# A change to a kernel

A Trainium2 kernel in raw Bass. Each change is traced through the code before it is run; then its result is given, and at the end why.

## The inputs

From the reference program:

~~~python
kernel_name = 'mk_seq_postln_d2_jaxref_r4_19a700'
~~~

The reference program's inputs, by name, type and shape:

~~~text
L0_attn_x: float32 [4, 2048, 256]
L0_attn_Wqkvg: float32 [1024, 256]
L0_attn_bqkvg: float32 [1024]
L0_attn_wave_frequency: float32 [16]
L0_attn_wave_damping: float32 [16]
L0_attn_wave_phase: float32 [16]
L0_attn_field_coupling: float32 [16, 16]
L0_attn_Wout: float32 [256, 256]
L0_attn_bout: float32 [256]
L0_ffn_sim_matrix: float32 [256, 16]
L0_ffn_gates: float32 [16]
L0_ffn_q_proj: float32 [16, 256, 64]
L0_ffn_k_proj: float32 [16, 256, 64]
L0_ffn_v_proj: float32 [16, 256, 64]
L0_ffn_o_proj: float32 [16, 64, 256]
L1_attn_W_in: float32 [256, 1024]
L1_attn_conv_w: float32 [512, 1, 4]
L1_attn_conv_b: float32 [512]
L1_attn_W_x: float32 [512, 32]
L1_attn_W_dt: float32 [512, 512]
L1_attn_b_dt: float32 [512]
L1_attn_A_log: float32 [16]
L1_attn_D: float32 [512]
L1_attn_W_out: float32 [512, 256]
L1_ffn_router_indices: int32 [512, 2]
L1_ffn_routing_weights: float32 [512, 8]
L1_ffn_gate_up_proj: float32 [8, 256, 512]
L1_ffn_gate_up_proj_bias: float32 [8, 512]
L1_ffn_down_proj: float32 [8, 256, 256]
L1_ffn_down_proj_bias: float32 [8, 256]
~~~

## The kernel

This version passes the check below. Parts that the changes do not touch are left out, as marked.

~~~python
import math
from contextlib import ExitStack
import concourse.bass as bass
from concourse import mybir
F32 = mybir.dt.float32
F32R = mybir.dt.float32r
BF16 = mybir.dt.bfloat16
I32 = mybir.dt.int32
ALU = mybir.AluOpType
ACT = mybir.ActivationFunctionType
AX = mybir.AxisListType
P = 128
BATCH, SEQ, D = 4, 2048, 256
TILES = SEQ // P
CHUNK = 512
CHUNKS = SEQ // CHUNK
# ... lines 17 to 19 left out
LAST = FIELD - 2
EXPERTS, EHD = 16, 64
QKV = 3 * EHD
# ... lines 23 to 27 left out
HALF = SEQ // 2
def build_program(nc, t, out):
    kpad = nc.dram_tensor("kernel_rows", (HEADS, 640), F32).ap()
    x2_dram = nc.dram_tensor("x_after_layer0", (BATCH, SEQ, D), F32).ap()
    x2T_dram = nc.dram_tensor("xT_after_layer0", (BATCH, D, SEQ), F32).ap()
    bc_dram = nc.dram_tensor("bc_rows", (2 * STATE, SEQ), F32).ap()
    top = ExitStack()
    with top:
        def tile(stack, name, shape, dt=F32):
            return stack.enter_context(nc.sbuf_tensor(name, shape, dt))
        sems = {}
        def sem(name):
            if name not in sems:
                sems[name] = top.enter_context(nc.semaphore(name))
            return sems[name]
# ... lines 43 to 47 left out
        def bank(i, n=1):
            return PS[:, i * CHUNK:(i + n) * CHUNK]
# ... lines 50 to 121 left out
def layer0(nc, t, out, top, tile, sem, sems, clear, bank, ident, ones, half_pow, layer_norm, kpad, x2_dram,
           x2T_dram):
    with ExitStack() as L:
# ... lines 125 to 127 left out
        wo = [tile(L, "wo_" + part, [P, EXPERTS * EHD // P, D], F32R) for part in ("hi", "lo")]
# ... lines 129 to 137 left out
        xT = tile(L, "xT", [P, KC, SEQ])
        with ExitStack() as s:
# ... lines 140 to 155 left out
            wo_in = tile(s, "wo_in", [P, EXPERTS * EHD // P, D])
# ... lines 157 to 308 left out
def wave_branch(nc, t, b, s, tile, sem, bank, ident, tok, xT, wqkvg, bq, bg_half, bout, wout, toep, cct,
                layer_norm):
    qg = tile(s, "qg", [P, KC, SEQ])
# ... lines 312 to 321 left out
    with nc.Block() as block:
# ... lines 323 to 358 left out
        def _(dve):
# ... lines 360 to 364 left out
            for u, (c, n) in enumerate(units):
                w, at = u % 2, slice(n * CHUNK, (n + 1) * CHUNK)
# ... lines 367 to 371 left out
                dve.scalar_tensor_tensor(qg[:, c, at], tmp[:, w, 4, :], 1.0, qf[:, 0, :], ALU.add, ALU.mult)
# ... lines 373 to 384 left out
                    reverse(c, FIELD // P - 1)
    tr, trc, cv, cvc, fcr = (sem(n) for n in ("dep_tr", "dep_copied", "conv_ready", "conv_copied", "field_ready"))
    wd, mm, su = sem("wave_done"), sem("wout_ready"), sem("wout_used")
    ln1 = layer_norm("ln1", s, tok, xT)
    with nc.Block() as block:
        @block.tensor
        def _(pe):
            for sc in range(4):
                for c in range(KC):
                    last = pe.transpose(bank(sc)[:, c * P:(c + 1) * P], conv[:, c, sc * P:(sc + 1) * P], ident[:, :])
                last.then_inc(tr, 1)
            pe.wait_ge(trc, 4)
            for c in range(KC):
                steps = [(0, 0)] + [(e, sc) for sc in range(1, 4) for e in range(2)] + [(1, 0)]
                for q, (e, sc) in enumerate(steps):
                    for j in range(4):
                        h = c * 8 + 2 * j + e
                        last = pe.matmul(bank(4 + c)[32 * j:32 * j + 32, sc * P:FIELD], dpad[:, sc, h, :],
                                         toep[:, h, 0:FIELD - sc * P], start=(q == 0), stop=(q == len(steps) - 1),
                                         tile_position=(0, 32 * j))
                last.then_inc(cv, 1)
            pe.wait_ge(cvc, KC)
            for m in range(KC):
                for k in range(KC):
                    last = pe.matmul(bank(6 + m), cct[:, k, m * P:(m + 1) * P], conv[:, k, :],
                                     start=(k == 0), stop=(k == KC - 1))
                last.then_inc(fcr, 1)
            for i in range(TILES):
                pe.wait_ge(wd, i // 4 + 1)
                if i >= 6:
                    pe.wait_ge(su, i - 5)
                for k in range(KC):
                    last = pe.matmul(bank(i % 6)[:, 0:D],
                                     qg[:, k, i * P:(i + 1) * P], wout[:, k, :], start=(k == 0), stop=(k == KC - 1))
                last.then_inc(mm, 1)
                if i in (10, 14):
                    ln1.transpose(pe, (i - 10) // 4)
            ln1.transpose(pe, 2)
            ln1.transpose(pe, 3)
        @block.scalar
        def _(act):
            for c in range(KC):
                act.wait_ge(cv, c + 1)
                act.activation(conv[:, c, :], bank(4 + c), ACT.Copy).then_inc(cvc, 1)
            for g in range(TILES // 4):
                ln1.copy(act, g)
        @block.gpsimd
        def _(pool):
            for g in range(TILES // 4):
                ln1.root(pool, g)
        @block.vector
        def _(dve):
            for sc in range(4):
                dve.wait_ge(tr, sc + 1)
                src = bank(sc)[:, 0:D].rearrange("p (j e d) -> p j e d", e=2, d=HD)
                dst = dpad[:, sc, :, :].rearrange("p (j e) c -> p j e c", e=2)
                dve.tensor_copy(dst[:, :, 0, 0:HD], src[:, :, 0, :])
                dve.tensor_copy(dst[:, :, 1, HD:2 * HD], src[:, :, 1, :]).then_inc(trc, 1)
            for m in range(KC):
                dve.wait_ge(fcr, m + 1)
                dve.tensor_copy(lastg[:, m:m + 1], bank(6 + m)[:, LAST:LAST + 1])
                dve.tensor_tensor(qg[:, m, 0:LAST + 1], qg[:, m, 0:LAST + 1], bank(6 + m)[:, 0:LAST + 1], ALU.mult)
            dve.drain()
            for n in range(CHUNKS):
                at = slice(max(LAST + 1, n * CHUNK), (n + 1) * CHUNK)
                for m in range(KC):
                    op = dve.tensor_scalar(qg[:, m, at], qg[:, m, at], lastg[:, m:m + 1], None, ALU.mult)
                op.then_inc(wd, 1)
            for g in range(TILES // 4):
                for i in range(4 * g, 4 * g + 4):
                    dve.wait_ge(mm, i + 1)
                    dve.tensor_tensor(tok[:, i, :], tok[:, i, :], bank(i % 6)[:, 0:D], ALU.add).then_inc(su, 1)
                ln1.statistics(dve, g)
                if g:
                    ln1.scale(dve, g - 1)
            ln1.scale(dve, TILES // 4 - 1)
def head_mixture(nc, t, b, s, tile, sem, bank, ident, half_pow, tok, xT, wmoh, wo, simn, gate_sig, causal, ident_bf,
                 layer_norm, x2_dram, x2T_dram):
    rw = tile(s, "rw", [P, TILES, EXPERTS])
    attn = tile(s, "attn", [P, TILES, EHD])
# ... lines 465 to 471 stand in the diff
        top8 = tile(g, "top8", [P, TILES, 8])
        best = tile(g, "best", [P, TILES])
        ss, rs = tile(g, "ss", [P, TILES]), tile(g, "rs", [P, TILES])
        sq = tile(g, "sq", [P, 2, D])
        sr, sp_, lr, le, lx = (sem(n) for n in ("norm_sums", "norm_root", "logits_mm", "logits", "logits_exp"))
        with nc.Block() as block:
            @block.tensor
            def _(pe):
                for i in range(TILES):
                    for k in range(KC):
                        last = pe.matmul(bank(0, 4)[:, i * P:(i + 1) * P], xT[:, k, i * P:(i + 1) * P],
                                         simn[:, k, :], start=(k == 0), stop=(k == KC - 1))
                last.then_inc(lr, 1)
            @block.scalar
            def _(act):
                for i in range(TILES):
                    if i >= 2:
                        act.wait_ge(sr, i - 1)
                    act.activation(sq[:, i % 2, :], tok[:, i, :], ACT.Square, accum_out=ss[:, i:i + 1])\
                       .then_inc(sr, 1)
                act.wait_ge(le, 1)
                act.activation(ex[:, :, :], lg[:, :, :], ACT.Exp).then_inc(lx, 1)
            @block.gpsimd
            def _(pool):
                pool.wait_ge(sr, TILES)
                pool.tensor_tensor(rs[:, :], ss[:, :], half_pow[:, :], ALU.pow).then_inc(sp_, 1)
            @block.vector
            def _(dve):
                def wide(a):
                    return a.unsqueeze(2).broadcast_to([P, TILES, EXPERTS])
                dve.wait_ge(sp_, 1)
                dve.tensor_scalar(rs[:, :], rs[:, :], 1e-12, None, ALU.max)
                dve.drain()
                dve.reciprocal(rs[:, :], rs[:, :])
                dve.drain()
                dve.wait_ge(lr, 1)
                dve.tensor_tensor(lg[:, :, :], bank(0, 4).rearrange("p (i e) -> p i e", e=P)[:, :, 0:EXPERTS],
                                  wide(rs[:, :]), ALU.mult)
                dve.drain()
                dve.tensor_tensor(lg[:, :, :], lg[:, :, :],
                                  gate_sig[:, :].unsqueeze(1).broadcast_to([P, TILES, EXPERTS]), ALU.subtract)\
                   .then_inc(le, 1)
                dve.drain()
                for i in range(TILES):
                    dve.max(top8[:, i, :], lg[:, i, :])
                dve.drain()
                dve.tensor_copy(best[:, :], top8[:, :, 0])
                dve.drain()
                dve.memset(top8[:, :, 2:8], -3e38)
                dve.drain()
                for i in range(TILES):
                    dve.match_replace(rep[:, i, :], top8[:, i, :], lg[:, i, :], 1e30)
                dve.drain()
                dve.tensor_scalar(fb[:, :, :], rep[:, :, :], 1e29, None, ALU.is_gt)
                dve.tensor_scalar(best[:, :], best[:, :], 0.0, None, ALU.is_le)
                dve.drain()
                dve.tensor_tensor(fb[:, :, :], fb[:, :, :], wide(best[:, :]), ALU.mult)
                dve.wait_ge(lx, 1)
                dve.scalar_tensor_tensor(ex[:, :, :], lg[:, :, :], 0.0, ex[:, :, :], ALU.is_gt, ALU.mult)
                dve.drain()
                dve.tensor_tensor(ex[:, :, :], ex[:, :, :], fb[:, :, :], ALU.add)
                dve.drain()
                dve.tensor_reduce(ss[:, :], ex[:, :, :], AX.X, ALU.add)
                dve.drain()
                dve.reciprocal(ss[:, :], ss[:, :])
                dve.drain()
                dve.tensor_tensor(rw[:, :, :], ex[:, :, :], wide(ss[:, :]), ALU.mult)
    with ExitStack() as g:
# ... lines 540 to 545 stand in the diff
            "slab_ready", "weighed_by_act", "slab_used", "acc_used", "qk_ready", "qk_tr", "qk_hi_ready", "qk_lo_ready",
            "x_hi_ready", "x_lo_ready"))
        def expert_slab(e):
            return ((e + 1) * QKV - 1) // CHUNK
        def expert(e):
            return bank(0, SLABS)[:, e * QKV:(e + 1) * QKV]
        with nc.Block() as block:
            @block.gpsimd
            def _(pool):
                pool.memset(v[:, :, EHD:P], 0.0)
                for i in range(TILES):
                    pool.wait_ge(hi, i + 1)
                    if i >= 2:
# ... lines 559 to 564 stand in the diff
                    pe.wait_ge(qr, i + 1)
                    if i >= 2:
                        pe.wait_ge(ql, i - 1)
                    for w in range(2):
                        last = pe.transpose(bank(6 + i % 2)[:, w * P:(w + 1) * P],
                                            qk[:, i % 2, w, :, :].rearrange("p r d -> p (r d)"), ident[:, :])
                    last.then_inc(qt, 1)
                passes = [(x, part, k) for x, part in ((xhi, 0), (xhi, 1), (xlo, 0)) for k in range(KC)]
                for i in range(TILES):
                    pe.wait_ge(lo, i + 1)
                    for j in range(SLABS):
                        if i and j < 2:
                            pe.wait_ge(pa, 4 * (i - 1) + 3 + j)
                        if i and j:
                            pe.wait_ge(pu, (SLABS - 1) * (i - 1) + j)
                        for q, (x, part, k) in enumerate(passes):
                            last = pe.matmul(bank(j), x[:, i % 2, k, :],
                                             wmoh[part][:, k, j * CHUNK:(j + 1) * CHUNK],
                                             start=(q == 0), stop=(q == len(passes) - 1))
                        last.then_inc(pr, 1)
                    if i:
                        flip(i - 1)
                flip(TILES - 1)
            @block.vector
            def _(dve):
# ... lines 590 to 598 stand in the diff
                        if e == 4 or expert_slab(e) > expert_slab(e - 1):
                            dve.wait_ge(pr, SLABS * i + expert_slab(e) + 1)
                        if e == 4:
                            dve.wait_ge(pa, 4 * i + 4)
                        if e % 4 == 0:
                            dve.drain()
                        op = dve.scalar_tensor_tensor(acc[:, i % 2, e % 4, :], expert(e), rw[:, i, e:e + 1],
                                                      acc[:, i % 2, e % 4, :], ALU.mult, ALU.add)
                        done = (e + 1) * QKV // CHUNK - e * QKV // CHUNK
                        if done:
                            op.then_inc(pu, done)
                    dve.drain()
                    dve.tensor_tensor(acc2[:, :, :], acc[:, i % 2, 0:2, :], acc[:, i % 2, 2:4, :], ALU.add).then_inc(au, 1)
                    dve.drain()
                    if i >= 2:
                        dve.wait_ge(qt, i - 1)
                    dve.tensor_tensor(v[:, i, 0:EHD], acc2[:, 0, 2 * EHD:QKV], acc2[:, 1, 2 * EHD:QKV], ALU.add)
                    twice = [acc2[:, j, 0:2 * EHD].rearrange("p (w d) -> p w d", d=EHD).unsqueeze(2)
                             .broadcast_to([P, 2, 2, EHD]) for j in range(2)]
                    dve.tensor_tensor(qk[:, i % 2, :, :, :], twice[0], twice[1], ALU.add).then_inc(qr, 1)
                    if i >= 2:
                        low_parts(i - 2)
                low_parts(TILES - 2)
                low_parts(TILES - 1)
            @block.scalar
            def _(act):
                def round_x(i):
                    if i >= 2:
                        act.wait_ge(pr, SLABS * (i - 1))
                    act.activation(xhi[:, i % 2, :, :], xT[:, :, i * P:(i + 1) * P], ACT.Copy).then_inc(hi, 1)
                def weigh(i):
                    if i >= 2:
                        act.wait_ge(au, i - 1)
                    for e in range(4):
                        if e in (0, 2):
                            act.wait_ge(pr, SLABS * i + expert_slab(e) + 1)
                        act.activation(acc[:, i % 2, e, :], expert(e), ACT.Copy, scale=rw[:, i, e:e + 1]).then_inc(pa, 1)
                def round_qk(i):
                    act.wait_ge(qt, i + 1)
                    act.activation(q_parts[:, i * P:(i + 1) * P], bank(6 + i % 2)[:, 0:P], ACT.Copy)
                    act.activation(k_hi2[:, i * P:(i + 1) * P], bank(6 + i % 2)[:, P:2 * P], ACT.Copy)\
                       .then_inc(qc, 1)
                round_x(0)
                round_x(1)
                for i in range(TILES):
                    weigh(i)
                    if i + 2 < TILES:
                        round_x(i + 2)
                    if i:
                        round_qk(i - 1)
                round_qk(TILES - 1)
    with ExitStack() as g:
        prob = tile(g, "prob", [P, 2, SEQ])
        probT = tile(g, "probT", [P, 2, CHUNK])
        mx, den = tile(g, "mx", [P, TILES, CHUNKS]), tile(g, "den", [P, TILES, CHUNKS])
        mneg, dsum = tile(g, "mneg", [P, TILES]), tile(g, "dsum", [P, TILES])
        scale = 1.0 / math.sqrt(EHD)
        sr, mr, pr, tr, tc, pv, ou = (sem(n) for n in (
            "scores_ready", "max_ready", "probs_ready", "probs_tr", "probs_copied", "pv_done", "attn_used"))
        chunks = [(i, c, min(CHUNK, (i + 1) * P - c * CHUNK)) for i in range(TILES)
                  for c in range(-(-(i + 1) * P // CHUNK))]
        first = {i: min(n for n, x in enumerate(chunks) if x[0] == i) for i in range(TILES)}
        first[TILES] = len(chunks)
        with nc.Block() as block:
            @block.sync
            def _(sp):
                sp.dma_start(xT[:, :, :], t["xT"][(b + 1) % BATCH].rearrange("(k p) n -> p k n", p=P))\
                  .then_inc(sem("next_xT"), 16)
                sp.wait_ge(sem("next_xT"), 16)
            @block.tensor
            def _(pe):
                def scores(i):
                    tile_q = slice(i * P, (i + 1) * P)
                    for n in range(first[i], first[i + 1]):
                        _, c, keys = chunks[n]
                        if i and c < first[i] - first[i - 1]:
                            pe.wait_ge(pr, first[i - 1] + c + 1)
# ... lines 676 to 682 stand in the diff
                                             stop=True)
                        last.then_inc(sr, 1)
                def values(n):
                    i, c, keys = chunks[n]
                    pe.wait_ge(tc, n + 1)
                    if c == 0 and i >= 2:
                        pe.wait_ge(ou, i - 1)
                    for j in range(keys // P):
                        a = c * (CHUNK // P) + j
                        last = pe.matmul(bank(6 + i % 2)[:, 0:P], probT[:, n % 2, j * P:(j + 1) * P],
                                         v[:, a, :], start=(a == 0), stop=(a == i))
                    last.then_inc(pv, 1)
                scores(0)
                for i in range(TILES):
                    if i + 1 < TILES:
                        scores(i + 1)
                    for n in range(first[i], first[i + 1]):
                        _, c, keys = chunks[n]
                        pe.wait_ge(pr, n + 1)
                        if n >= 2:
                            pe.wait_ge(tc, n - 1)
                        for j in range(keys // P):
                            a = c * CHUNK + j * P
                            last = pe.transpose(bank(4 + n % 2)[:, j * P:(j + 1) * P], prob[:, i % 2, a:a + P],
                                                ident[:, :])
                        last.then_inc(tr, 1)
                        if n:
                            values(n - 1)
                values(len(chunks) - 1)
            @block.vector
            def _(dve):
                def maximum(i):
                    for n in range(first[i], first[i + 1]):
                        _, c, keys = chunks[n]
                        dve.wait_ge(sr, n + 1)
                        dve.reduce_max(mx[:, i, c:c + 1], bank(c)[:, 0:keys], axis=AX.X)
                    dve.drain()
                    top = mx[:, i, 0:1]
                    if first[i + 1] - first[i] > 1:
                        top = mneg[:, i:i + 1]
                        dve.reduce_max(top, mx[:, i, 0:first[i + 1] - first[i]], axis=AX.X)
                        dve.drain()
                    dve.tensor_scalar(mneg[:, i:i + 1], top, -scale, None, ALU.mult).then_inc(mr, 1)
                def result(i):
                    dve.wait_ge(pr, first[i + 1])
                    dve.reduce_sum(dsum[:, i:i + 1], den[:, i, 0:first[i + 1] - first[i]], axis=AX.X)
                    dve.drain()
                    dve.reciprocal(dsum[:, i:i + 1], dsum[:, i:i + 1])
                    dve.drain()
                    dve.wait_ge(pv, first[i + 1])
                    dve.tensor_scalar(attn[:, i, :], bank(6 + i % 2)[:, 0:EHD], dsum[:, i:i + 1], None, ALU.mult)\
                       .then_inc(ou, 1)
                maximum(0)
                for i in range(TILES):
                    if i + 1 < TILES:
                        maximum(i + 1)
                    for n in range(first[i], first[i + 1]):
                        keys = chunks[n][2]
                        dve.wait_ge(tr, n + 1)
                        if n >= 2:
                            dve.wait_ge(pv, n - 1)
                        dve.tensor_copy(probT[:, n % 2, 0:keys], bank(4 + n % 2)[:, 0:keys]).then_inc(tc, 1)
                        if i and n == first[i]:
                            result(i - 1)
                result(TILES - 1)
            @block.scalar
            def _(act):
                for i in range(TILES):
                    act.wait_ge(mr, i + 1)
                    for n in range(first[i], first[i + 1]):
                        _, c, keys = chunks[n]
                        act.activation(prob[:, i % 2, c * CHUNK:c * CHUNK + keys], bank(c)[:, 0:keys], ACT.Exp,
                                       bias=mneg[:, i:i + 1], scale=scale, accum_out=den[:, i, c:c + 1])\
                           .then_inc(pr, 1)
    heads.close()
    with ExitStack() as g:
        x2T = tile(g, "x2T_out", [P, KC, SEQ])
        mix = tile(g, "mix", [P, 2, EXPERTS, EHD])
        mix_hi, mix_lo = (tile(g, n, [P, 2, 8, P], F32R) for n in ("mix_hi", "mix_lo"))
        mr, tr, th, tc, yr, yu, st = (sem(n) for n in (
# ... lines 763 to 765 left out
        with nc.Block() as block:
# ... lines 767 to 778 left out
            def _(pool):
                for i in range(TILES):
                    if i >= 2:
                        pool.wait_ge(tr, 2 * i - 2)
                    pool.tensor_tensor(mix[:, i % 2, :, :],
                                       attn[:, i, :].unsqueeze(1).broadcast_to([P, EXPERTS, EHD]),
                                       rw[:, i, :].unsqueeze(2).broadcast_to([P, EXPERTS, EHD]), ALU.mult)\
# ... lines 786 to 856 left out
def layer1(nc, t, out, top, tile, sem, sems, clear, bank, ident, ones, layer_norm, x2_dram, x2T_dram, bc_dram):
    with ExitStack() as L:
        kept = tile(L, "kept", [P, MOE_TOK // P, D])
        with ExitStack() as W:
# ... lines 861 to 868 left out
            bc3 = tile(W, "bc3", [P, SEQ], BF16)
            tok = tile(W, "tok1", [P, TILES, D])
            xT = tile(W, "x2T", [P, KC, SEQ])
# ... lines 872 to 914 left out
def state_space(nc, b, s, tile, sem, bank, ident, tok, xT, w_in, w_dt, w_x, w_out, cw, cb, bdt, dskip, a_neg, pick, bc3,
                x2_dram, x2T_dram, bc_dram, kept, layer_norm, out):
    LATE = TILES // 2
    u = tile(s, "u", [P, KI, SEQ])
    dt = tile(s, "dt", [P, KI, SEQ])
    dtu = tile(s, "dtu", [P, KI, SEQ])
    with ExitStack() as g:
# ... lines 922 to 933 left out
        rest = dtu[0:2 * STATE, KI - 1, HALF:SEQ]
        bc_bank, dt_bank = [4, 6], [6, 4, 6, 4, 0, 2, 4, 6]
        with nc.Block() as block:
# ... lines 937 to 1040 left out
            def _(dve):
# ... lines 1042 to 1055 left out
                def split_bc(half):
                    at = slice(half * HALF, (half + 1) * HALF)
                    dve.wait_ge(bcc, half + 1)
                    dve.tensor_copy(bc3[0:32, at], bc[:, :])
                    dve.drain()
                    dve.tensor_tensor(rest, bc[:, :], bc3[0:32, at], ALU.subtract)
# ... lines 1062 to 1064 left out
                    dve.tensor_copy(bc3[32:64, at], mid[:, :])
                    dve.tensor_tensor(bc3[64:96, at], rest, mid[:, :], ALU.subtract).then_inc(bs, 1)
# ... lines 1067 to 1071 left out
                def softplus(v):
                    half, m = units[v]
                    at = slice(half * HALF, (half + 1) * HALF)
                    dve.wait_ge(ln, 2 * v + 2)
                    dve.scalar_tensor_tensor(dt[:, m, at], bank(dt_bank[v], 2), bdt[:, m:m + 1], dtu[:, m, at],
                                             ALU.add, ALU.max).then_inc(du, 1)
                    dve.drain()
                    dve.tensor_tensor(dtu[:, m, at], dt[:, m, at], u[:, m, at], ALU.mult)
# ... lines 1080 to 1102 left out
    with ExitStack() as g:
# ... lines 1104 to 1113 left out
        last = len(units) - 1
# ... lines 1115 to 1130 left out
        with nc.Block() as block:
            @block.tensor
            def _(pe):
                def spread(row, half, at, ready):
                    for j in range(2):
                        op = pe.matmul(bank(at + j), pick[:, row, :],
# ... lines 1137 to 1162 left out
            def _(sp):
# ... lines 1164 to 1168 left out
                for v, (r, n) in enumerate(units):
                    at = where(r)[2]
# ... lines 1171 to 1177 left out
                    sp.dma_start(c_sb[:, v % 3, :], bc_dram[N + n, at].partition_broadcast(P)).then_inc(cl[v % 3], 16)
            @block.scalar
            def _(act):
                def decay(v):
                    r, n = units[v]
                    m, _, at = where(r)
# ... lines 1184 to 1187 left out
                    act.activation(decay_at(v), dt[:, m, at], ACT.Exp, scale=a_neg[:, n:n + 1]).then_inc(dr, 1)
# ... lines 1189 to 1201 left out
            def _(pool):
                def times_u(v):
                    p = on_pool.index(v)
                    m, _, at = where(units[v][0])
                    pool.wait_ge(bl[p % 2], 16 * (p // 2 + 1))
                    pool.tensor_tensor(bu_at[p % 2], bu_at[p % 2], dtu[:, m, at], ALU.mult).then_inc(bp, 1)
# ... lines 1208 to 1216 left out
            def _(dve):
                def times_u(v):
                    r, n = units[v]
                    m, _, at = where(r)
                    dve.wait_ge(br, spread_upto(v))
                    dve.tensor_tensor(b_bank(v), dtu[:, m, at], b_bank(v), ALU.mult).then_inc(bd, 1)
# ... lines 1223 to 1239 left out
                def collect_y(r):
                    m, _, at = where(r)
                    dve.wait_ge(yr, N * (r + 1))
                    dve.scalar_tensor_tensor(dt[:, m, at], u[:, m, at], dskip[:, m:m + 1], bank(Y, 2), ALU.mult,
# ... lines 1244 to 1252 left out
    with ExitStack() as g:
# ... lines 1254 to 1260 left out
        with nc.Block() as block:
# ... lines 1262 to 1305 left out
            def _(dve):
                def gate(u):
                    n, h = units[u]
                    at = slice(n * CHUNK, (n + 1) * CHUNK)
# ... lines 1310 to 1314 left out
                    dve.tensor_tensor(dt[:, 2 * h:2 * h + 2, at], dt[:, 2 * h:2 * h + 2, at], th[:, u % 2, :, :],
# ... lines 1316 to 1345 left out
            def _(sp):
# ... lines 1347 to 1349 left out
                for n in range(CHUNKS):
                    at = slice(n * CHUNK, (n + 1) * CHUNK)
                    sp.wait_ge(pr, 2 * n + 2)
                    sp.dma_start(xT[:, :, at],
                                 x2T_dram[(b + BATCH - 1) % BATCH].rearrange("(k p) n -> p k n", p=P)[:, :, at])\
# ... lines 1355 to 1370 left out
    two = tile(s, "two", [1, P])
# ... lines 1372 to 1486 left out
def _layout(x):
# ... lines 1488 to 1492 left out
    return {
# ... lines 1494 to 1506 left out
        "Wo": g("L0_ffn_o_proj").reshape(EXPERTS * EHD, D),
# ... lines 1508 to 1523 left out
def kernel(**inputs):
# ... lines 1525 to 1533 left out
    out = nc.dram_tensor("out", (BATCH, SEQ, D), F32, kind="ExternalOutput").ap()
# ... lines 1535 to 1537 left out
~~~

## The check

Each version is built for the chip and then run in the instruction-level simulator with its race detector on. The run must end, and the outputs must be finite and agree with the reference within bounds. A version can fail by a data race, a semaphore race, a deadlock, NaN or inf, wrong values, a read of memory that it has not written, or a refusal by the build. The simulator fills memory that was never written with NaN and refuses most reads of bytes that still belong to an earlier tile. The race detector takes semaphore waits and drains, with what follows from them, as order. Queue order serves between TensorE's matmuls and transposes, except in the row-tile case below; on another engine it does not order a compute instruction's write after an earlier compute instruction's read, whatever the distance. It also counts as data races, when nothing orders them, two engines on one PSUM bank and 32-partition quadrant, reads included; two matmuls from different row tiles of one tiling mode into one bank and quadrant; and two Pool instructions in which different Q7 cores both read or both write the same 16 partitions, the cores being counted from each operand's start partition. A wait on an engine's compute instruction covers its earlier compute instructions. Most reads of SBUF or PSUM bytes last written under another tensor's name are refused, padding included.

## Change 1, to the kernel above

~~~diff
--- before.py
+++ after.py
@@ -465,7 +465,7 @@
     heads = s.enter_context(ExitStack())
     q_parts = tile(heads, "q_parts", [P, SEQ], F32R)
     k_hi2 = tile(heads, "k_hi2", [P, SEQ], F32R)
-    k_lo = tile(heads, "k_lo", [EHD, SEQ], F32R)
+    k_lo = tile(heads, "k_lo", [P, SEQ], F32R)
     v = tile(heads, "v", [P, TILES, P])
     with ExitStack() as g:
         lg, ex, fb, rep = (tile(g, n, [P, TILES, EXPERTS]) for n in ("lg", "ex", "fb", "rep"))
@@ -540,6 +540,7 @@
         acc = tile(g, "acc", [P, 2, 4, QKV])
         acc2 = tile(g, "acc2", [P, 2, QKV])
         qk = tile(g, "qk", [P, 2, 2, 2, EHD])
+        kz = sem("k_lo_zeroed")
         xhi, xlo = (tile(g, n, [P, 2, KC, P], F32R) for n in ("xhi", "xlo"))
         SLABS = EXPERTS * QKV // CHUNK
         pr, pa, pu, au, qr, qt, qc, ql, hi, lo = (sem(n) for n in (
@@ -559,6 +560,8 @@
                         pool.wait_ge(pr, SLABS * (i - 1))
                     pool.tensor_tensor(xlo[:, i % 2, :, :], xT[:, :, i * P:(i + 1) * P],
                                        xhi[:, i % 2, :, :].bitcast(F32), ALU.subtract).then_inc(lo, 1)
+                    if i == 1:
+                        pool.memset(k_lo[:, :].bitcast(F32), 0.0).then_inc(kz, 1)
             @block.tensor
             def _(pe):
                 def flip(i):
@@ -590,9 +593,11 @@
                 def low_parts(i):
                     at = slice(i * P, (i + 1) * P)
                     dve.wait_ge(qc, i + 1)
+                    if i == 0:
+                        dve.wait_ge(kz, 1)
                     dve.tensor_tensor(q_parts[EHD:P, at], bank(6 + i % 2)[EHD:P, 0:P], q_parts[EHD:P, at].bitcast(F32),
                                       ALU.subtract)
-                    dve.tensor_tensor(k_lo[:, at], bank(6 + i % 2)[0:EHD, P:2 * P], k_hi2[0:EHD, at].bitcast(F32),
+                    dve.tensor_tensor(k_lo[0:EHD, at], bank(6 + i % 2)[0:EHD, P:2 * P], k_hi2[0:EHD, at].bitcast(F32),
                                       ALU.subtract).then_inc(ql, 1)
                 for i in range(TILES):
                     for e in range(4, EXPERTS):
@@ -676,7 +681,7 @@
                         at = slice(c * CHUNK, c * CHUNK + keys)
                         pe.matmul(bank(c)[:, 0:keys], q_parts[:, tile_q], k_hi2[:, at], start=True, stop=False)
                         diagonal = n == first[i + 1] - 1
-                        last = pe.matmul(bank(c)[:, 0:keys], q_parts[0:EHD, tile_q], k_lo[:, at], start=False,
+                        last = pe.matmul(bank(c)[:, 0:keys], q_parts[:, tile_q], k_lo[:, at], start=False,
                                          stop=not diagonal)
                         if diagonal:
                             last = pe.matmul(bank(c)[:, keys - P:keys], ident_bf[:, :], causal[:, :], start=False,
~~~

### Trace

1. The diff, hunk by hunk.
- `k_lo` grows from `[EHD, SEQ]` (64 partitions) to `[P, SEQ]`, still F32R.
- New semaphore `kz`, named `k_lo_zeroed`.
- Pool, at `i == 1`: `pool.memset(k_lo[:, :].bitcast(F32), 0.0).then_inc(kz, 1)`.
- DVE `low_parts(0)` waits `kz >= 1`; the `k_lo` write is narrowed to `k_lo[0:EHD, at]`.
- The second scores matmul reads `q_parts[:, tile_q]` and `k_lo[:, at]` over 128 partitions instead of 64.

2. Space. A row is 2048 × 4 = 8192 bytes before and after, and a 64-partition tile already reserves its bytes on all 128 partitions. The total is unchanged.

3. Is every byte of `k_lo` written before it is read? The memset covers partitions 0..127, columns 0..2047. `low_parts(i)` for i = 0..13 inside the loop, then 14 and 15, overwrites partitions 0..63 in columns `i*128..(i+1)*128`. Partitions 64..127 keep the zeros. The readers sit in the next block, behind the same block boundary that orders the `low_parts` writes. `q_parts[64:128]` is written by `round_qk` and `low_parts` for all 16 tiles, and the first scores matmul already reads `q_parts[:, tile_q]` in full. The name written is `k_lo` through a bitcast view, so no foreign-name read arises.

4. Is the memset ordered against the DVE writes? `low_parts(0)` is called at loop trip i = 2 and contains `dve.wait_ge(kz, 1)` ahead of both `tensor_tensor` instructions. `low_parts(1)` to `low_parts(15)` follow that wait on the same queue. The write-after-write is closed by `dve.wait_ge(kz, 1)`.

5. Can the new wait deadlock? The memset follows Pool trip 1, which needs only `hi >= 2`; `round_x(0)` and `round_x(1)` are the first ACT instructions and have no waits. `kz` reaches 1 with no dependence on DVE, so no cycle forms.

6. Semaphore counts. `kz` has one increment and one wait per call of `head_mixture`, so a single increment meets it. The function takes a batch index `b`. `sem` stores `k_lo_zeroed` in `sems`, the dictionary passed to `layer0` together with `clear`; the clearing lines are left out. The printed lines give `kz` the same creation path as `hi` and `lo`, and the increment and wait both lie inside the block.

7. Pool neighbours. The memset writes all 128 partitions from partition 0, so core k writes partitions 16k..16k+15. The neighbours are the `xlo` subtraction at trips 1 and 2 and `pool.memset(v[:, :, EHD:P], 0.0)`, all starting at partition 0 with 128 partitions. The core-to-partition mapping is identical and the tensors are disjoint, so the Q7 rule is not triggered. `k_lo` lives in `heads`, allocated before the routing and expert tiles, so it overlaps none of them.

8. Values. The added contraction rows are `q_parts[64:128]` times zeros. Those rows hold the finite low parts of q, so each added product is 0 and the scores equal q_hi·k_hi + q_lo·k_hi + q_hi·k_lo as before. Both operands start at partition 0 with K = 128; the matmuls into `bank(c)` share one row tile and stand in TensorE queue order. The `start` and `stop` flags are untouched.

9. Is the operand legal as an F32R input? `k_lo` is consumed by the matmul as F32R. Every printed writer of an F32R tile writes it under its F32R type: `act.activation(xhi[...])`, `pool.tensor_tensor(xlo[...])`, `act.activation(q_parts[...])`, `act.activation(k_hi2[...])`, `dve.tensor_tensor(q_parts[...])`, `dve.tensor_tensor(k_lo[...])`. `.bitcast(F32)` appears on inputs only. The whole hi/lo scheme rests on an F32R write being a rounding step, and the Trainium skill, DMA: Bandwidth & Descriptors, states that a float32r destination always counts as a cast, so F32R is not a mere relabelling of F32. The new memset is the first writer through an F32 view, and for partitions 64..127 it is the last writer of bytes that the matmul reads as F32R. A build check that an F32R matmul operand be produced as F32R would refuse this. The Trainium skill does not say whether that check exists, nor whether it follows a bitcast memset. Zero is exact in either format, so the simulated values are unaffected; the question is open only at build.

10. Weighing. Space, ordering, deadlock, counts, Q7 mapping and values each close on printed lines. The riskiest new synchronised access is the DVE write to `k_lo[0:EHD, at]` after the Pool memset, closed by `dve.wait_ge(kz, 1)`. The one unclosed item is step 9, a possible refusal that would come first, but no printed line or stated rule establishes it. On the printed lines the version is expected to pass, with a refusal by the build over the F32-typed producer as the main alternative.

Verdict before the run: it passes the check (chance of passing: 57 in 100).

### Result

The version passed the check. It also gave the right result on a Trainium2 chip.

## Why change 1 passed

A near version failed with a data race:

~~~text
RaceCondition: Serialization hazard (Pool instruction with Q7 core 4 writing SBUF partitions 64-79 then Pool instruction with Q7 core 0 writing SBUF partitions 64-79): the earlier instruction is Pool instruction #25 and engine Pool is only synchronized with Pool instructions through #24 when the current instruction issues; two Q7 cores both reading, or both writing, the same 16 SBUF partitions at the same time can corrupt data and hang the Pool engine (seen on trn2 hardware). Make the Pool engine wait for the earlier instruction's completion before it issues the current one.
Earlier instruction:
[cut]
~~~

From that version to this one:

~~~diff
--- before.py
+++ after.py
@@ -541,4 +541,5 @@
         acc2 = tile(g, "acc2", [P, 2, QKV])
         qk = tile(g, "qk", [P, 2, 2, 2, EHD])
+        kz = sem("k_lo_zeroed")
         xhi, xlo = (tile(g, n, [P, 2, KC, P], F32R) for n in ("xhi", "xlo"))
         SLABS = EXPERTS * QKV // CHUNK
@@ -554,5 +555,4 @@
             def _(pool):
                 pool.memset(v[:, :, EHD:P], 0.0)
-                pool.memset(k_lo[EHD:P, :].bitcast(F32), 0.0)
                 for i in range(TILES):
                     pool.wait_ge(hi, i + 1)
@@ -561,4 +561,6 @@
                     pool.tensor_tensor(xlo[:, i % 2, :, :], xT[:, :, i * P:(i + 1) * P],
                                        xhi[:, i % 2, :, :].bitcast(F32), ALU.subtract).then_inc(lo, 1)
+                    if i == 1:
+                        pool.memset(k_lo[:, :].bitcast(F32), 0.0).then_inc(kz, 1)
             @block.tensor
             def _(pe):
@@ -592,4 +594,6 @@
                     at = slice(i * P, (i + 1) * P)
                     dve.wait_ge(qc, i + 1)
+                    if i == 0:
+                        dve.wait_ge(kz, 1)
                     dve.tensor_tensor(q_parts[EHD:P, at], bank(6 + i % 2)[EHD:P, 0:P], q_parts[EHD:P, at].bitcast(F32),
                                       ALU.subtract)
~~~

The weak point is the Pool queue, where the new memset has no wait against its neighbours. The deciding rule comes from the message and the check: two Q7 cores must not both read, or both write, the same 16 partitions in unordered Pool instructions (the message), with cores counted from each operand's start partition (the check).

The near version issued `pool.memset(k_lo[EHD:P, :].bitcast(F32), 0.0)` directly after `pool.memset(v[:, :, EHD:P], 0.0)`. The `v` memset starts at partition 0, so partitions 64-79 fall to core 64 / 16 = 4. The `k_lo` memset starts at `EHD` = 64, so the same partitions fall to core 0. That matches "core 4" then "core 0"; these two memsets are likely the pair, since the instruction text is cut. The tensors are disjoint, which did not help.

This version writes `k_lo[:, :]` from partition 0, so every printed Pool write in the block has the same core mapping. The wider memset also covers partitions 0..63, which `low_parts` writes, and `dve.wait_ge(kz, 1)` orders that pair. Omitting that wait: not run.

The near version on a chip: not run.

The trace in hindsight. Step 7 decided it: all Pool operands start at partition 0 with 128 partitions, so the core mapping is identical. Its added remark that the tensors are disjoint carries no weight, since the near version failed on disjoint tensors. Step 4 closed the overlap of the memset with the DVE writes through `dve.wait_ge(kz, 1)`. Step 6 rested on the left-out clearing lines, and step 9 on a guess about a build check. The run raised no semaphore race over `kz`, and the result settles step 9: the build accepted the memset through `.bitcast(F32)` as a writer of an F32R matmul operand, with the right result on the chip.

To carry over. When a Pool instruction is added without a wait, compare its operands' start partitions with those of the neighbouring Pool instructions: a different start over shared partitions that both read, or both write, is flagged even for disjoint tensors. When a memset is widened to start at partition 0, check that the other writers of the newly covered partitions wait for it.
